# A change to a kernel

A Trainium2 kernel in raw Bass. Each change is traced through the code before it is run; then its result is given, and at the end why.

## The inputs

The reference program's inputs, by name, type and shape:

~~~text
x: float32 [8, 256, 256]
ctx_2048: float32 [8, 77, 512]
mask_BxS2_ik0: int32 [8, 77]
g_xattn: float32 [2]
g_ffn: float32 [2]
L0_xattn_b: float32 [1]
L0_ffn_gate_w: float32 [64, 256]
L0_ffn_gate_bias: float32 [64]
L0_ffn_Wg: float32 [64, 176, 256]
L0_ffn_Wu: float32 [64, 176, 256]
L0_ffn_Wd: float32 [64, 256, 176]
L0_ffn_Sg: float32 [352, 256]
L0_ffn_Su: float32 [352, 256]
L0_ffn_Sd: float32 [256, 352]
L1_xattn_w_qkv: float32 [768, 256]
L1_xattn_w_proj: float32 [256, 256]
L1_xattn_b_proj: float32 [256]
L1_ffn_norm_w: float32 [256]
L1_ffn_w1: float32 [1024, 256]
L1_ffn_w3: float32 [1024, 256]
L1_ffn_w2: float32 [256, 1024]
L1_ffn_gate_w: float32 [8, 256]
L1_ffn_a1: float32 [8, 16, 256]
L1_ffn_b1: float32 [8, 1024, 16]
L1_ffn_a3: float32 [8, 16, 256]
L1_ffn_b3: float32 [8, 1024, 16]
L1_ffn_a2: float32 [8, 16, 1024]
L1_ffn_b2: float32 [8, 256, 16]
~~~

## The kernel

This version passes the check below. Parts that the changes do not touch are left out, as marked.

~~~python
from contextlib import ExitStack
import concourse.bass as bass
from concourse import mybir
F32 = mybir.dt.float32
F32R = mybir.dt.float32r
BF16 = mybir.dt.bfloat16
FP16 = mybir.dt.float16
I32 = mybir.dt.int32
ALU = mybir.AluOpType
ACT = mybir.ActivationFunctionType
AX = mybir.AxisListType.X
P = 128
BATCH, SEQ, D = 8, 256, 256
T = BATCH * SEQ
NT = T // P
# ... lines 16 to 72 left out
def after(eng, sem, count):
    if not (isinstance(count, int) and count <= 0):
        eng.wait_ge(sem, count)
def bass_flamingo(nc, A, out):
    with ExitStack() as ctx:
# ... lines 78 to 96 left out
        ident = sb("ident", [P, P])
# ... lines 98 to 262 left out
        ps = ctx.enter_context(nc.psum_tensor("ps", [P, 8, 512], F32))
# ... lines 264 to 271 left out
        a_n, a_t, a_nT, a_s, a_sub, a_exp = (sem(n) for n in ("a_n", "a_t", "a_nT", "a_s", "a_sub", "a_exp"))
# ... lines 273 to 333 left out
        def table(eng, row, first, n, low, high):
            _, values = nc.values_load_multi_w_load_instructions(
# ... lines 336 to 421 left out
        def _(sp):
# ... lines 423 to 559 left out
        def _(pool):
            own = Chain(pool, pool_own)
            pool.memset(zero[:], 0.0).then_inc(const_ready, 1)
            own.step(pool.memset(ident[:], 0.0))
# ... lines 564 to 568 left out
            own.step(pool.affine_select(out=ident[:], in_=ident[:], compare_op=ALU.not_equal, fill=1.0, base=0,
                                        pattern=[[-1, P]], channel_multiplier=1))
            own.step(pool.affine_select(out=triu[:], in_=triu[:], compare_op=ALU.is_gt, fill=0.0, base=0,
                                        pattern=[[1, P]], channel_multiplier=-1))
            own.step(pool.affine_select(out=tri8[:], in_=tri8[:], compare_op=ALU.is_gt, fill=0.0, base=0,
# ... lines 574 to 702 left out
            def context(b, r):
# ... lines 704 to 710 left out
                pool.tensor_tensor(ktmp[:], rows.bitcast(F32), klow[:].unsqueeze(2).broadcast_to([P, HP1, NKEY]), ALU.mult).then_inc(d_ck, 1)
# ... lines 712 to 718 left out
            def spread_rec(b, g):
# ... lines 720 to 722 left out
                pool.tensor_copy(recX[:], rec[:, g, :, :].rearrange("p h t -> p t h").unsqueeze(3).broadcast_to([P, TB, HG1, P // HG1])).then_inc(d_rx, 1)
# ... lines 724 to 745 left out
            def pool_batch(b, s, i):
# ... lines 747 to 777 left out
                if b == BATCH - 2:
                    own.link(pool.memset(triE[:], 1.0))
                    pool.affine_select(out=triE[:], in_=triE[:], compare_op=ALU.is_gt, fill=0.0, base=0,
                                       pattern=[[1, E1], [-1, E1]], channel_multiplier=0).then_inc(const_ready, 1)
            def f_masks(b):
# ... lines 783 to 785 left out
                for kind in range(3):
                    pool.tensor_copy(maskS[:, kind, :, :].rearrange("p t (e r) -> p t e r", e=E1),
                                     selE[:, kind, tiles, :].unsqueeze(3).broadcast_to([P, TB, E1, R1]))
                pool.tensor_copy(maskS[:, 3, :, :], rho[:, tiles].unsqueeze(2).broadcast_to([P, TB, ER])).then_inc(f_low, 1)
# ... lines 790 to 815 left out
        def _(act):
            act.wait_ge(ld_small, 64)
            act.activation(tg[:], gates[:], ACT.Tanh).then_inc(tanh_ready, 1)
            def a_copy_nT(t, r):
                act.wait_ge(a_t, t + 1)
                after(act, a_s, t - 1)
                act.copy(nT[:, r, :, :], ps[:, 0, 0:D].rearrange("p (c n) -> p c n", c=DC)).then_inc(a_nT, 1)
# ... lines 823 to 915 left out
            def d_unit(b, r, j):
                act.wait_ge(d_p, UNITS * b + j + 1)
                bank, _ = unit_bank(b, j)
                two = ps[:, bank, :].rearrange("p (c n) -> p c n", c=DC)
# ... lines 920 to 923 left out
                elif j == U_V:
                    for e in range(2):
                        i = act.copy(v1[:, r, 1:3, :, 3 * e, :], ps[:, bank, :].rearrange("p (t h e d) -> p t h e d", t=TB, h=HP1, e=2)[:, :, :, e, :])
                elif j == U_Q:
                    i = act.activation(kqh[:, 1, :, :], two, ACT.Copy, scale=float(DH1) ** -0.5)
                else:
                    m, p = rows_of(j)
                    if m:
                        for h in range(2):
                            rows = slice(h * (P // 2), (h + 1) * (P // 2))
                            i = act.copy(qP[rows, p:p + 2, h, :], ps[rows, bank, :].rearrange("p (c n) -> p c n", c=DC))
# ... lines 935 to 963 left out
                act.copy(lT[0][:, r, :, :, :], lF).then_inc(f_low, 1)
            def f_copy_half():
                act.wait_ge(f_half, 1)
                act.wait_ge(d_ck, CK * BATCH)
                act.copy(maskT[:, 0, 0:2, :], ps[:, HEAD_BANK, :].rearrange("p (k n) -> p k n", k=2)).then_inc(f_half, 1)
            def f_copy_rest():
                act.wait_ge(f_low, LOW_TURNED)
                act.copy(maskT[:, 0, 2:4, :], ps[:, HEAD_BANK, :].rearrange("p (k n) -> p k n", k=2)).then_inc(f_low, 1)
            def e_exp(tiles, phase):
                act.wait_ge(e_sel, SEL_STEPS * phase + SEL_LESS)
                act.activation(pr[:, tiles, :], pr[:, tiles, :], ACT.Exp).then_inc(e_sel, 1)
            def f_head(k):
                if k == SELECT_AT[0]:
                    e_exp(EARLY_E, 0)
                if k == HEAD_HIGH_AT:
                    act.wait_ge(d_p, UNITS * BATCH)
                    act.wait_ge(d_el, len(RESTS) * BATCH)
                    f_high_nT(0, 0, 0)
                if k == HEAD_HALF_AT + 1:
                    f_copy_half()
                if k == HEAD_TURN_AT + 1:
                    f_copy_rest()
                if k == HEAD_COPY_AT:
                    act.wait_ge(d_s, STEPS * (BATCH - 1))
                    f_high_lT(0, 0)
            def d_batch(b, r, i):
                for k in range(STEPS):
                    if n := at_step(b, k + AHEAD - 1):
                        d_softmax(*n)
                    if last_batch(b):
                        f_head(k)
                    for j, steps in enumerate(unit_at(b)):
                        if k == steps[-1] + 1 and not last_batch(b):
                            d_unit(b + 1, 1 - r, j)
                    if k % 2:
                        d_copy_pT(b, k)
                    if n := group_end(b, k, COPY_AT):
                        d_copy_group(*n)
            for j in range(UNITS):
                d_unit(0, 0, j)
            for k in range(AHEAD - 1):
                d_softmax(0, k)
            batches(act, d_batch)
            d_copy_group(BATCH - 1, NG1 - 1)
            def f_silu(b, f, second):
                n = chunk(b, f)
                act.wait_ge(f_d if second else f_h, n + 1)
                after(act, f_g2 if second else f_g1, n)
                act.activation(sl[:, int(second), :], ps[:, f % 4, 0:SEQ], ACT.Silu).then_inc(f_s2 if second else f_s1, 1)
            def f_high_g(b, f):
                n = chunk(b, f)
                act.wait_ge(f_g1, n + 1)
                act.wait_ge(f_g2, n + 1)
                after(act, f_dn, n - 1)
                act.copy(gT[0][:, f % 2, :, :], gg[:, f % 2, :, :]).then_inc(f_gh, 1)
                act.wait_ge(f_gs, n + 1)
                act.copy(gsT[0][:, f % 2, :], gsum[:, f % 2, :]).then_inc(f_gsh, 1)
            def f_batch(b, r, i):
                for f in range(FC1):
                    if f == LATE_EXP_AT and isinstance(b, int) and b == 0:
                        e_exp(LATE_E, 1)
                    if f == PREP_AT + 1 and not last_batch(b):
                        f_copy_masks(b + 1, 1 - r)
                    f_silu(b, f, False)
                    if f == LOW_AT + 1 and not last_batch(b):
                        f_high_lT(b + 1, 1 - r)
                    if n := chunk_back(b, f, 1):
                        f_silu(*n, True)
                        f_high_g(*n)
                    if f == OUT_AT and not last_batch(b):
                        f_high_nT(b + 1, 1 - r, i + r)
            batches(act, f_batch)
            f_silu(BATCH - 1, FC1 - 1, True)
            f_high_g(BATCH - 1, FC1 - 1)
        @block.tensor
        def _(pe):
            def mm(o, lhsT, rhs, start, stop, **kw):
                return pe.matmul(o, lhsT, rhs, start=start, stop=stop, **kw)
            def transpose_n(bank, r):
                for c in range(DC):
# ... lines 1044 to 1052 stand in the diff
                after(pe, a_sub, t - 1)
                for c in range(DC):
                    last = mm(ps[:, 1 + 2 * r + c, 0:HC0 * NKEY], nT[:, r, c, :], kA[:, bass.ds(DC * b + c, 1), :], True, True)
                last.then_inc(a_s, 1)
            def a_step(t, r, i):
                pe.wait_ge(a_exp, t + 1)
                after(pe, a_pT, 2 * t)
                for h in range(H0):
                    last = pe.transpose(ps[0:NKEY, 5 + h // HC0, (h % HC0) * P:(h % HC0 + 1) * P], pA[:, r, h, :], ident[:])
# ... lines 1062 to 1084 stand in the diff
            def b_transpose(t):
                pe.wait_ge(b_n, t + 1)
                after(pe, b_nT, t - 1)
                for c in range(DC):
                    last = pe.transpose(ps[:, 3 * (t % 2), c * P:(c + 1) * P], nB[:, t, c * P:(c + 1) * P], ident[:])
                last.then_inc(b_t, 1)
            b_transpose(0)
            for t in range(NT):
                if t + 1 < NT:
                    b_transpose(t + 1)
                pe.wait_ge(b_nT, t + 1)
                after(pe, b_sig, t - 1)
# ... lines 1097 to 1102 stand in the diff
            pe.wait_ge(a_od, NT)
            pe.wait_ge(a_pT, 2 * NT)
            def transpose_rows(slot, bank, at=0):
                for c in range(DC):
                    last = pe.transpose(ps[:, bank, at + c * P:at + (c + 1) * P], xg[:, slot, c * P:(c + 1) * P], ident[:])
                return last
            def transpose_h(slot, bank, at=0):
                for c in range(2):
                    last = pe.transpose(ps[0:IC, bank, at + c * P:at + (c + 1) * P], hC[:, slot, c * IC:(c + 1) * IC], ident[:])
                return last
            def s_transpose(t, r, i):
                pe.wait_ge(s_x[r], 16 * (i + 1))
                after(pe, s_xT, t)
                transpose_rows(r, 0).then_inc(s_tx, 1)
            def s_down(t, r):
                after(pe, s_y, t)
                pe.wait_ge(s_hT, t + 1)
                for f in range(2):
                    for c in range(2):
                        last = mm(ps[:, 6, 0:D], hT[:, f, c, :], wdn[:, f, c, :], f == 0 and c == 0, f == 1 and c == 1)
                last.then_inc(c_dn, 1)
            def s_transpose_h(t):
                pe.wait_ge(s_h, 2 * t + 2)
                after(pe, s_hT, t)
                for f in range(2):
                    last = transpose_h(f, 4, 2 * P * f)
                last.then_inc(s_th, 1)
            def s_step(t, r, i):
                first = isinstance(t, int) and t == 0
                pe.wait_ge(s_xT, t + 1)
                for f in range(2):
                    after(pe, s_silu, 2 * t + f - 1)
                    after(pe, s_u, 2 * t + f - 1)
                    for c in range(DC):
                        last = mm(ps[:, 2 + f, 0:GU], xT[:, r, c, :], wgu[:, f, c, :], c == 0, c == DC - 1)
                    last.then_inc(s_gu, 1)
                    if f == 0 and not first:
                        s_transpose_h(t - 1)
                if not (isinstance(t, int) and t + 1 == NT):
                    s_transpose(t + 1, 1 - r, i + r)
                if not first:
                    s_down(t - 1, 1 - r)
            POS = (1, 5)
            def places():
                pe.wait_ge(b_sel, 1)
                HT = NT // 2
                for g in range(2):
                    mm(ps[:, POS[g], :], triu[:], selb[:, g * HT:(g + 1) * HT, :], True, False)
                    mm(ps[:, POS[g], :], onesb[:], cselb[:, g * HT:(g + 1) * HT, :], False, True)
                mm(ps[:, 7, 0:E0], onesb[:], cselb[:, NT, :], True, True).then_inc(b_pos, 1)
            def block_rows():
                pe.wait_ge(b_eb, 1)
                for g in range(2):
                    n = min(P, NBLK - g * P)
                    last = mm(ps[0:1, 7, P * (g + 1):P * (g + 1) + n], eB[:, g:g + 1], ident[:, 0:n], True, True)
                last.then_inc(b_pos, 1)
            def onehots(t, r):
                for k in range(TOPK):
                    pe.wait_ge(b_oh, TOPK * t + k + 1)
                    if k == DVE_K:
                        pe.wait_ge(b_ohp, t + 1)
                    start = isinstance(t, int) and t == 0 and k == 0
                    stop = isinstance(t, int) and t == NT - 1 and k == TOPK - 1
                    mm(ps[:, POS[1], 0:NBLK], ohP[:, r, k, :], ohB[:, r, k, :], start, stop).then_inc(b_ohu, 1)
            s_transpose(0, 0, 0)
            s_step(0, 0, 0)
            s_step(1, 1, 0)
            with pe.Fori(1, PLACES_AT // 2) as i:
                for r in range(2):
                    s_step(2 * i + r, r, i)
            places()
            for t in range(PLACES_AT, FILL_AT):
                s_step(t, t % 2, t // 2)
            block_rows()
            def step_and_onehots(t, r, i):
                s_step(t, r, i)
                for s in range(2):
                    onehots(2 * t - 2 * FILL_AT + s, 2 * r + s)
            step_and_onehots(FILL_AT, 0, FILL_AT // 2)
            step_and_onehots(FILL_AT + 1, 1, FILL_AT // 2)
# ... lines 1183 to 1206 left out
            def c_step(j):
                n = j
                if j < NRUN:
# ... lines 1210 to 1212 left out
                    for c in range(DC):
                        last = mm(ps[:, 2 + n % 2, 0:GU], xT[:, n % 2, c, :], wgu[:, bass.ds(slot, 1), c, :], c == 0, c == DC - 1)
# ... lines 1215 to 1217 left out
                if j > 0:
# ... lines 1219 to 1222 left out
                    for c in range(2):
                        last = mm(ps[:, 6 + s2, 0:D], hT[:, s2, c, :], wdn[:, bass.ds(slot, 1), c, :], c == 0, c == 1)
# ... lines 1225 to 1240 left out
            def d_unit(b, j, parts=(0, 1)):
                bank, last_unit = unit_bank(b, j)
# ... lines 1243 to 1247 left out
                if j < U_K:
                    pe.wait_ge(d_n, TB * b + TB)
                    for r in range(TB):
                        for c in range(DC):
                            last = pe.transpose(ps[:, bank, (c * TB + r) * P:(c * TB + r + 1) * P], nS[:, r, c * P:(c + 1) * P], ident[:])
                elif j in (U_K, U_Q):
                    at = D if j == U_K else 0
                    for g in parts:
                        for c in range(DC):
                            last = mm(ps[:, bank, g * SEQ:(g + 1) * SEQ], wqkv[:, c, at + g * P:at + (g + 1) * P], nTD[:, c, :], c == 0, c == DC - 1)
                elif j == U_V:
                    for r in parts:
                        for c in range(DC):
                            last = mm(ps[:, bank, r * D:(r + 1) * D], nTD[:, c, r * P:(r + 1) * P], wqkv[:, c, 2 * D:3 * D], c == 0, c == DC - 1)
                else:
# ... lines 1263 to 1266 left out
                    for e in range(2):
                        p = p0 + e
                        o = ps[:, bank, e * SEQ:(e + 1) * SEQ]
                        mm(o, place[:, 2 - 2 * m, p % NPAR, :], kqh[:, m, p // NPAR, :], True, False)
                        last = mm(o, place[:, 3 - 2 * m, p % NPAR, :], kql[:, m, p // NPAR, :], False, True)
                if 1 in parts:
                    last.then_inc(d_p, 1)
            def d_scores(b, k, s):
# ... lines 1275 to 1280 left out
                mm(ps[:, score_bank(k), 0:NKP], qP[:, h // 2, h % 2, t * P:(t + 1) * P], kM[:, s, h // 2, :], True, True).then_inc(d_s, 1)
            KEYS_AT = (0, NKEY, NKEY + P)
            def d_transpose(b, k):
                pe.wait_ge(d_exp, STEPS * b + k + 1)
                after(pe, d_eva if k % 2 else d_evd, H1 * b + k // 2)
                for c, at in enumerate(KEYS_AT):
                    last = pe.transpose(ps[:, 5 + k % 2, c * P:(c + 1) * P], pD[:, k % AHEAD, at:at + P], ident[:])
                last.then_inc(d_pt, 1)
            def d_values(b, h0, s, i):
# ... lines 1290 to 1296 left out
                for c, rows in enumerate((NKEY, P, P)):
                    for n in range(h0, h0 + HPV):
                        h = ORDER[n]
                        at = 32 * (h // 2 % HQ)
                        last = mm(ps[at:at + 32, 4, 0:SEQ], v1[0:rows, s, c, h // 2, 2 * (h % 2):2 * (h % 2) + 2, :].rearrange("p a d -> p (a d)"), pT[0:rows, n % (2 * HPV), c, :],
# ... lines 1302 to 1304 left out
            def d_sums(b, g):
# ... lines 1306 to 1310 left out
                for t in range(TB):
                    last = pe.transpose(ps[:, 3, t * P:(t + 1) * P], recX[:, t, :, :].rearrange("p h n -> p (h n)"), ident[:])
                last.then_inc(d_den, 1)
            def d_project(b, t, part):
# ... lines 1315 to 1317 left out
                for g in range(part * NG1 // 2, (part + 1) * NG1 // 2):
                    last = mm(ps[:, 3, D:2 * D], attN[:, g, t * P:(t + 1) * P], wproj[:, g, :], g == 0, g == NG1 - 1)
                if part:
                    last.then_inc(d_pr, 1)
            def e_turn(b, r):
# ... lines 1323 to 1325 left out
                for c in range(DC):
                    last = pe.transpose(ps[:, 3, D + c * P:D + (c + 1) * P], nS[:, r, c * P:(c + 1) * P], ident[:])
                last.then_inc(e_in, 1)
            def e_logits(b, bank, at):
                pe.wait_ge(ld_e, 16 * 5)
                pe.wait_ge(e_in, e_copied(b, TB - 1))
                for r in range(TB):
                    for c in range(DC):
                        last = mm(ps[:, bank, at + r * E1:at + (r + 1) * E1], nTs[:, c, r * P:(r + 1) * P], ga13[:, c, 0:E1], c == 0, c == DC - 1)
                last.then_inc(e_in, 1)
            def head_masks(kind):
                for j in range(2):
                    for t in range(TB):
                        at = j * SEQ + t * P
                        last = pe.transpose(ps[:, HEAD_BANK, at:at + P], maskS[:, kind + j, t, :], ident[:])
# ... lines 1341 to 1352 left out
            def f_ranks(b, r, bank):
                pe.wait_ge(f_low, LOW_STEPS * b + LOW_COPIED)
                for m in range(2):
                    for c in range(DC):
                        last = mm(ps[:, bank, m * SEQ:(m + 1) * SEQ], ga13[:, c, E1 + m * ER:E1 + (m + 1) * ER],
                                  nA[:, r, c, :], c == 0, c == DC - 1)
                last.then_inc(f_low, 1)
            def split_products(o, stationary, moving, start, stop, **kw):
                for n, (a, b) in enumerate(((0, 0), (0, 1), (1, 0))):
                    last = mm(o, stationary[a], moving[b], start and n == 0, stop and n == 2, **kw)
# ... lines 1363 to 1416 left out
            def late_turn():
                pe.wait_ge(e_in, E_STEPS * (BATCH - 1) + E_NORMED[1])
                for r in range(TB):
                    for c in range(DC):
                        last = pe.transpose(ps[:, 6, r * D + c * P:r * D + (c + 1) * P], nS[:, r, c * P:(c + 1) * P], ident[:])
                    last.then_inc(e_in, 1)
            def f_masks(b):
# ... lines 1424 to 1426 left out
                for kind in range(4):
                    for t in range(TB):
                        at = (kind % 2) * SEQ + t * P
                        last = pe.transpose(ps[:, 6 + kind // 2, at:at + P], maskS[:, kind, t, :], ident[:])
# ... lines 1431 to 1468 left out
            def f_low_out(b):
                pe.wait_ge(f_out, OUT_STEPS * b + OUT_ADDED)
                for t in range(TB):
                    last = mm(ps[:, 4, t * D:(t + 1) * D], um[:, 0, t * P:(t + 1) * P], b2T[:], False, True, skip_group_check=True)
# ... lines 1473 to 1497 left out
        def _(dve):
# ... lines 1499 to 1548 left out
            def a_less_max(t, r, b):
# ... lines 1550 to 1552 left out
                sub.link(dve.tensor_tensor(sA[:, r, :, :].rearrange("p (c h) k -> p c h k", c=DC),
                                           ps[:, 1 + 2 * r:3 + 2 * r, 0:HC0 * NKEY].rearrange("p c (h k) -> p c h k", h=HC0),
                                           bias0[:, bass.ds(b, 1), :].unsqueeze(2).broadcast_to([P, DC, HC0, NKEY]), ALU.add))
                sub.link(dve.tensor_reduce(mxA[:, r, :], sA[:, r, :, :], AX, ALU.max))
                dve.tensor_tensor(sA[:, r, :, :], sA[:, r, :, :], mxA[:, r, :].unsqueeze(2).broadcast_to([P, H0, NKEY]),
                                  ALU.subtract).then_inc(a_sub, 1)
            def a_step(t, r, i):
# ... lines 1560 to 1571 left out
                dve.tensor_tensor(oA[:], o[:, :, 0:DH0], recA[:].unsqueeze(2).broadcast_to([P, H0, DH0]), ALU.mult).then_inc(a_od, 1)
# ... lines 1573 to 1578 left out
                own.step(dve.scalar_tensor_tensor(out=x[:, bass.ds(t, 1), :], in0=oA[:].rearrange("p h d -> p (h d)").unsqueeze(1),
# ... lines 1580 to 1602 left out
            def ranks(vals, nt, n, gt, eq, tri, rk, chain=own):
                other = vals.unsqueeze(2).broadcast_to([P, nt, n, n])
                this = vals.unsqueeze(3).broadcast_to([P, nt, n, n])
# ... lines 1606 to 1609 left out
                chain.link(dve.tensor_tensor(e3, e3, tri[:].rearrange("p i j -> p (i j)").unsqueeze(1).broadcast_to([P, nt, n * n]), ALU.mult))
                chain.link(dve.tensor_tensor(gt, gt, eq, ALU.add))
                chain.link(dve.tensor_reduce(rk, gt, AX, ALU.add))
            def choose(tiles):
# ... lines 1614 to 1618 left out
                def of_group(a):
                    return a.unsqueeze(2).broadcast_to([P, nt * NG, GE])
                own.link(dve.tensor_tensor(sfc_.rearrange("p (t g) e -> p t (g e)", t=nt), scores[:, tiles, :],
                                           gb0[:].unsqueeze(1).broadcast_to([P, nt, E0]), ALU.add))
# ... lines 1623 to 1651 left out
                dve.tensor_tensor(rw_, rw_, ssum_.unsqueeze(2).broadcast_to([P, nt, E0]), ALU.mult).then_inc(b_rw, 1)
# ... lines 1653 to 1678 left out
            for g, bank in enumerate((1, 5)):
                own.step(dve.tensor_tensor(key[:, g * HT:(g + 1) * HT, :], ps[:, bank, :].rearrange("p (t e) -> p t e", e=E0),
                                           off[:].unsqueeze(1).broadcast_to([P, HT, E0]), ALU.add))
# ... lines 1682 to 1761 left out
            def e_copy(b, r, bank, at):
# ... lines 1763 to 1765 left out
                dve.tensor_tensor(nTs[:, :, r * P:(r + 1) * P], ps[:, bank, at:at + D].rearrange("p (c n) -> p c n", c=DC),
                                  nwP[:].unsqueeze(2).broadcast_to([P, DC, P]), ALU.mult).then_inc(e_in, 1)
            def e_take(b, bank, at):
                dve.wait_ge(e_in, E_STEPS * b + E_LOGITS)
                dve.tensor_copy(lg[:, TB * b:TB * (b + 1), :], ps[:, bank, at:at + TB * E1].rearrange("p (t e) -> p t e", t=TB)).then_inc(e_in, 1)
            def select(tiles, phase, gt, eq, part):
# ... lines 1772 to 1776 left out
                def of_tile(a):
                    return a.unsqueeze(2).broadcast_to([P, nt, E1])
# ... lines 1779 to 1788 left out
                other = pr_.unsqueeze(2).broadcast_to([P, nt, E1, E1])
                this = pr_.unsqueeze(3).broadcast_to([P, nt, E1, E1])
# ... lines 1791 to 1794 left out
                if part == 4:
                    dve.wait_ge(const_ready, 4)
                    e3 = eq_.rearrange("p (t i) j -> p t (i j)", t=nt)
                    norms.link(dve.tensor_tensor(e3, e3, triE[:].rearrange("p i j -> p (i j)").unsqueeze(1).broadcast_to([P, nt, E1 * E1]), ALU.mult))
# ... lines 1799 to 1905 left out
            def f_low_in(b, r, bank):
                dve.wait_ge(f_low, LOW_STEPS * b + LOW_RANKS)
                both = ps[:, bank, :].rearrange("p (m n) -> p m n", m=2)
                for which, kind in enumerate((0, 2)):
                    last = dve.tensor_tensor(lF[:, which, :, :], both, maskT[:, r, kind, None, :].broadcast_to([P, 2, SEQ]), ALU.mult)
# ... lines 1911 to 2101 left out
~~~

## The check

Each version is built for the chip and then run in the instruction-level simulator with its race detector on. The run must end, and the outputs must be finite and agree with the reference within bounds. A version can fail by a data race, a semaphore race, a deadlock, NaN or inf, wrong values, a read of memory that it has not written, or a refusal by the build. The simulator fills memory that was never written with NaN and refuses most reads of bytes that still belong to an earlier tile.

## Change 1, to the kernel above

~~~diff
--- before.py
+++ after.py
@@ -1044,9 +1044,14 @@
                     last = pe.transpose(ps[:, bank, c * P:(c + 1) * P], nS[:, r, c * P:(c + 1) * P], ident[:])
                 return last
             pe.wait_ge(const_ready, 2)
-            def a_transpose(t, r):
+            two_idents = ident[:].unsqueeze(1).broadcast_to([P, 2, P])
+            def keep_busy(bank, n):
+                for _ in range(n):
+                    mm(ps[:, bank, 0:2 * P], ident[:], two_idents, True, True)
+            def a_transpose(t, r, fill=0):
+                after(pe, a_nT, t)
+                keep_busy(0, fill)
                 pe.wait_ge(a_n, t + 1)
-                after(pe, a_nT, t)
                 transpose_n(0, r).then_inc(a_t, 1)
             def a_scores(t, r, b):
                 pe.wait_ge(a_nT, t + 1)
@@ -1062,23 +1067,33 @@
                 last.then_inc(a_pt, 1)
                 if not (isinstance(t, int) and t + 2 >= NT):
                     a_scores(t + 2, r, i + 1)
-                if not (isinstance(t, int) and t + 3 >= NT):
+                else:
+                    keep_busy(1 + 2 * r, 5)
+                early = isinstance(t, int) and t < 2
+                if not (early or isinstance(t, int) and t + 3 >= NT):
                     a_transpose(t + 3, 1 - r)
                 after(pe, a_od, t)
+                if early:
+                    keep_busy(7, 4)
                 n = DH0 + 1
                 for h in range(H0):
                     if h % HC0 == 0:
                         pe.wait_ge(a_pT, 2 * t + h // HC0 + 1)
                     last = mm(ps[:, 7, h * n:(h + 1) * n], pTA[:, h, :], vA[:, bass.ds(i, 1), h, :], True, True)
                 last.then_inc(a_o, 1)
+                if early:
+                    a_transpose(t + 3, 1 - r, 8 * t)
+            keep_busy(7, 28)
             a_transpose(0, 0)
             a_transpose(1, 1)
             pe.wait_ge(ld_k, 16 * HC0)
             a_scores(0, 0, 0)
             a_transpose(2, 0)
             a_scores(1, 1, 0)
+            keep_busy(7, 6)
             pe.wait_ge(ld_a, 16 * BATCH)
             pairs(pe, a_step, ahead=4)
+            keep_busy(4, 10)
             pe.wait_ge(ld_b, 32)
             pe.wait_ge(a_nT, NT)
             pe.wait_ge(a_sub, NT)
@@ -1097,6 +1112,8 @@
                 for c in range(DC):
                     last = mm(ps[:, 1 + t % 2, 0:E0], nT[:, t % 2, c, :], gw0[:, c, :], c == 0, c == DC - 1)
                 last.then_inc(b_l, 1)
+                if t % 2:
+                    keep_busy(4, 1)
             pe.wait_ge(ld_sh, 32)
             pe.wait_ge(b_nT, NT)
             pe.wait_ge(b_sig, NT)
~~~

### Trace

1. The diff, in order.
 - `two_idents`, a step-0 view of `ident` as [P, 2, P]; `keep_busy(bank, n)`, n matmuls into `ps[:, bank, 0:256]`, no semaphore.
 - `a_transpose` gains `fill`; its wait on `a_nT` goes before the wait on `a_n`; the fill goes to bank 0.
 - `a_step`: where t + 2 >= NT, five matmuls into bank 1 + 2r; for integer t < 2, four into bank 7, and `a_transpose(t + 3, 1 - r, 8 * t)` moves behind the `a_o` increment.
 - Around the loop: 28 into bank 7, 6 into bank 7, then 10 into bank 4.
 - Phase B: one into bank 4 after each odd t.

2. Operands. `ident` is [P, P] in SBUF, used as the moving operand in `block_rows` and as the identity of every transpose. Lengths: K = 128, M = 128, N = 2 x 128 = 256 fp32, which is 1024 bytes of a 2048-byte bank. The Trainium skill's PSUM page limits one matmul output to a bank, and this is within it. Stationary and moving operand share a dtype. A three-dimensional moving operand against a two-dimensional output already stands in `a_scores`, with `kA[:, bass.ds(DC * b + c, 1), :]`. A step of 0 on a read names no byte outside `ident`. Legal on TensorE.

3. Is `ident` written before the first filler? The first call is `keep_busy(7, 28)`. In execution order `pe.wait_ge(const_ready, 2)` stands before it, since the definitions between issue nothing. The wait is the one that guards the transposes' reads of `ident`; Pool's increments beyond the first are left out. The new calls move no read ahead of that wait.

4. Bank 7 before and in the early steps. The 28 and the 6 come before any `a_o`, so no reader of bank 7 has been released. In step t = 0, `after(pe, a_od, 0)` emits nothing, and bank 7 holds only filler. In t = 1, `a_od >= 1` comes before `keep_busy(7, 4)`; `a_od` is incremented by the DVE instruction that reads `o[:, :, 0:DH0]` for step 0. Could DVE still be reading the denominators? `recA` is an input of that same multiply, so it has been computed earlier. The PE-DVE overlap in bank 7 is closed.

5. Do fillers leave bits or values behind? Each has start True and clears the bank's bits in the quadrants it writes. Each following `a_o` product also has start and stop True, so it overwrites. The filler stands before the `for h` loop, so it cannot cover a finished head. No open accumulation group is crossed there.

6. Bank 0 fill. t = 0 gives fill 0. t = 1 gives `a_transpose(4, 0, 8)`: first `a_nT >= 4`, then eight fillers, then `a_n >= 5`, then the transposes. `a_copy_nT` increments `a_nT` on the ACT copy that reads bank 0, so four increments mean the copies of 0 to 3 are done. The next copy waits for `a_t >= 5`, which follows the transposes that overwrite columns 0 to 255. No filler value reaches `nT`.

7. Can swapping the `a_nT` and `a_n` waits block? Both had to be met before the transposes anyway and nothing is issued between them except the fill, which releases nobody. For t = 3, `a_nT >= 3` needs transposes 0 to 2, all issued ahead of the loop. No new cycle.

8. Can moving `a_transpose(3)` and `a_transpose(4)` block? Step 0 now needs `a_pT >= 1` and 2 before `a_t` reaches 4. `a_pt` of step 0 is already raised and `a_scores(2)` issued, with `a_nT >= 3` from the earlier transposes. Step 1 issues `a_scores(3)`, needing `a_nT >= 4`; transpose 3 now stands at the end of step 0, still before it. Step 2 needs `a_nT >= 5` for `a_scores(4)`; transpose 4 is at the end of step 1. A cycle would arise if the engine that increments `a_pT` waited for `a_t >= 4` before copying step 0's pT. That order lies in left-out lines; the printed lines show no such wait ahead of the copies. The question stays open as a small risk.

9. If `pairs` passes a register for the first steps, `early` is False and the old order holds. Each tile is transposed once either way: t = 0 and 1 take the end call and skip the middle one; t = 2 to 12 take the middle one; 13 to 15 take neither.

10. The tail fillers. t = 14, r = 0 writes bank 1; t = 15, r = 1 writes bank 3. DVE reads banks 1-2 or 3-4 in `a_less_max`, whose final subtract raises `a_sub`. The removed `a_scores` call carried `after(pe, a_sub, t + 1)`; does anything replace it? `a_step` began with `pe.wait_ge(a_exp, t + 1)`. The exponential consumes the subtracted `sA`, so `a_exp >= 15` or 16 comes after `a_sub` of that tile, hence after the PSUM read. While t = 14 fills bank 1, DVE may read tile 15 in banks 3 and 4, which differ. The ACT wait itself is not printed, but the data dependency demands it.

11. `keep_busy(4, 10)` runs before `pe.wait_ge(a_sub, NT)`. Bank 4 is 1 + 2 + 1, the second score bank of r = 1, last read for t = 15. PE has passed `a_exp >= 16` in step 15, so that read has ended. Nothing later reads these scores.

12. Phase B. `b_transpose` uses banks 0 and 3, `b_l` banks 1 and 2; bank 4 has no user among the printed phase-B lines. The filler comes after `last.then_inc(b_l, 1)`, so the products keep their increment. The next printed writer of bank 4 is `s_transpose_h` on PE; the PSUM page of the Trainium skill states that matmuls complete in program order, so its values land after the filler.

13. Weighing. No printed line gives a conflict, stale value or illegal operand. The riskiest new accesses are the tail writes to banks 1, 3 and 4 ahead of an explicit `a_sub` wait, closed by `pe.wait_ge(a_exp, t + 1)`. What remains is the unseen order of the `a_pT` copies against `a_t`, a possible deadlock. The forecast is a pass.

Verdict before the run: it passes the check (chance of passing: 80 in 100).

### Result

The version passed the check. It also gave the right result on a Trainium2 chip.

## Why change 1 passed

A near version failed with a data race:

~~~text
PsumBankConflict: PSUM bank conflict (core 0): Activation READ(ps) and the earlier PE WRITE(ps) both use PSUM bank 0, partitions 0-31, and nothing orders them: the earlier instruction is PE instruction #44 and engine Activation is only synchronized with PE instructions through #36.
Prior Instruction I-7517 :  PE Matmult out=[dt.float32@ps_set+256:[[4096, 128], [1, 256]]] in=[dt.float32@ident_set:[[128, 128], [0, 2], [1, 128]], dt.float32@ident_set:[[128, 128], [1, 128]]] start_tensor_calc=True stop_tensor_calc=True tile_size=(128, 128) tile_position=(0, 0) 
[cut]
~~~

From that version to this one:

~~~diff
--- before.py
+++ after.py
@@ -1046,10 +1046,11 @@
             pe.wait_ge(const_ready, 2)
             two_idents = ident[:].unsqueeze(1).broadcast_to([P, 2, P])
-            def keep_busy(unused, n):
+            def keep_busy(bank, n):
                 for _ in range(n):
-                    mm(unused, ident[:], two_idents, True, True)
-            def a_transpose(t, r):
+                    mm(ps[:, bank, 0:2 * P], ident[:], two_idents, True, True)
+            def a_transpose(t, r, fill=0):
+                after(pe, a_nT, t)
+                keep_busy(0, fill)
                 pe.wait_ge(a_n, t + 1)
-                after(pe, a_nT, t)
                 transpose_n(0, r).then_inc(a_t, 1)
             def a_scores(t, r, b):
@@ -1059,5 +1060,4 @@
                     last = mm(ps[:, 1 + 2 * r + c, 0:HC0 * NKEY], nT[:, r, c, :], kA[:, bass.ds(DC * b + c, 1), :], True, True)
                 last.then_inc(a_s, 1)
-            UNUSED_A = ps[:, 0, 2 * P:4 * P]
             def a_step(t, r, i):
                 pe.wait_ge(a_exp, t + 1)
@@ -1069,9 +1069,11 @@
                     a_scores(t + 2, r, i + 1)
                 else:
-                    keep_busy(UNUSED_A, 5)
+                    keep_busy(1 + 2 * r, 5)
                 early = isinstance(t, int) and t < 2
                 if not (early or isinstance(t, int) and t + 3 >= NT):
                     a_transpose(t + 3, 1 - r)
                 after(pe, a_od, t)
+                if early:
+                    keep_busy(7, 4)
                 n = DH0 + 1
                 for h in range(H0):
@@ -1081,7 +1083,6 @@
                 last.then_inc(a_o, 1)
                 if early:
-                    keep_busy(UNUSED_A, 5 + 5 * t)
-                    a_transpose(t + 3, 1 - r)
-            keep_busy(UNUSED_A, 28)
+                    a_transpose(t + 3, 1 - r, 8 * t)
+            keep_busy(7, 28)
             a_transpose(0, 0)
             a_transpose(1, 1)
@@ -1090,8 +1091,8 @@
             a_transpose(2, 0)
             a_scores(1, 1, 0)
-            keep_busy(UNUSED_A, 6)
+            keep_busy(7, 6)
             pe.wait_ge(ld_a, 16 * BATCH)
             pairs(pe, a_step, ahead=4)
-            keep_busy(UNUSED_A, 12)
+            keep_busy(4, 10)
             pe.wait_ge(ld_b, 32)
             pe.wait_ge(a_nT, NT)
@@ -1113,5 +1114,5 @@
                 last.then_inc(b_l, 1)
                 if t % 2:
-                    keep_busy(UNUSED_A, 1)
+                    keep_busy(4, 1)
             pe.wait_ge(ld_sh, 32)
             pe.wait_ge(b_nT, NT)
~~~

The likeliest break was bank 0. The ACT copy `act.copy(nT[:, r, :, :], ps[:, 0, 0:D]...)` reads it after every transpose, and a filler raises no semaphore that ACT could wait for.

The rule is in the skill's PSUM page and in the message: two engines may not access one bank and quadrant at once, even at disjoint columns. The near version's `UNUSED_A = ps[:, 0, 2 * P:4 * P]` uses other columns of the same bank, and the message names a write at `ps_set+256`.

Counting matmuls and transposes only: 28 fillers, then `a_transpose(0, 0)` 29-30, `a_transpose(1, 1)` 31-32, scores 33-34, `a_transpose(2, 0)` 35-36, scores 37-38, six fillers 39-44. So #36 likely raised `a_t` to 3 and #44 is the last of `keep_busy(UNUSED_A, 6)`. ACT's copy for tile 2 waits only for #36.

This version sends those six to bank 7, which nothing reads before `a_o`. The fill left in bank 0 sits between `after(pe, a_nT, t)` and the transposes: at t = 4, copies 0 to 3 are done and the next needs `a_t` >= 5. In `a_step`, `after(pe, a_od, t)` guards bank 7; the fillers in banks 1, 3 and 4 come after the matching `a_exp` wait.

The trace in hindsight. Step 6 decided it: `a_nT >= 4` before the bank 0 fill, `a_t >= 5` before the next ACT copy. Steps 4, 10, 11 and 12 close the other banks.

A false word, in step 10: "The removed `a_scores` call". The diff removes no such call; it adds an `else` where t + 2 >= NT, and no score product was issued there before.

Step 10 rested on left-out lines for `a_exp` following the subtract, and said so; step 3 did for the second `const_ready` increment. Step 3 is wrong, though, that all of Pool's increments beyond the first are left out: the one on the `affine_select` of `triE` in `pool_batch` is printed, but it comes far too late to be the one that this wait needs. Step 8's open doubt, the order of the `a_pT` copies against `a_t`, is settled: the simulator ended and the chip gave the right result. Step 13 ranked the tail writes riskiest; the near version's run shows bank 0 breaking.

To carry over. When filler matmuls without a semaphore are added, check the whole PSUM bank they hit, in the quadrants they write, not only their columns: each other engine's accesses to that bank and quadrant must have ended, and its next access there must wait for a later PE matmul or transpose, or for an explicit PE drain.
